# A change to a kernel

A Trainium2 kernel in raw Bass. Each change is traced through the code before it is run; then its result is given, and at the end why.

## The inputs

From the reference program:

~~~python
kernel_name = 'mk_macaron_d2_jaxref_r8_8c9dd1'
~~~

The reference program's inputs, by name, type and shape:

~~~text
L0_attn_x: float32 [4, 512, 128]
L0_attn_W_qkv: float32 [128, 3072]
L0_attn_RF: float32 [16, 64, 64]
L0_attn_W_out: float32 [1024, 128]
L0_attn_b_out: float32 [128]
L0_ffn_w_gate: float32 [16, 128]
L0_ffn_w1_e: float32 [16, 64, 128]
L0_ffn_w3_e: float32 [16, 64, 128]
L0_ffn_w2_e: float32 [16, 128, 64]
L0_ffn_w1_s: float32 [128, 128]
L0_ffn_w3_s: float32 [128, 128]
L0_ffn_w2_s: float32 [128, 128]
L1_attn_w_qkv: float32 [128, 3072]
L1_attn_w_o: float32 [1024, 128]
L1_attn_log_p: float32 [16, 1, 1]
L1_attn_log_a: float32 [16, 1, 1]
L1_attn_w1: float32 [32, 32]
L1_attn_b1: float32 [32]
L1_attn_w2: float32 [32, 16]
L1_attn_b2: float32 [16]
L1_ffn_Wg: float32 [128, 512]
L1_ffn_bg: float32 [512]
L1_ffn_Wu: float32 [128, 512]
L1_ffn_bu: float32 [512]
L1_ffn_Wd: float32 [512, 128]
L1_ffn_bd: float32 [128]
L1_ffn_Wq: float32 [128, 512]
L1_ffn_keys: float32 [4, 64, 2, 64]
L1_ffn_down_embed: float32 [512, 128]
L1_ffn_up_embed: float32 [512, 128]
~~~

## The kernel

This version passes the check below. Parts that the changes do not touch are left out, as marked.

~~~python
from contextlib import ExitStack
from concourse import bass, mybir
F32 = mybir.dt.float32
F16 = mybir.dt.float16
BF16 = mybir.dt.bfloat16
ALU = mybir.AluOpType
ACT = mybir.ActivationFunctionType
AX_X = mybir.AxisListType.X
class Lane:
    def __init__(self, sem):
        self.sem = sem
        self.items = []
        self.n = 0
    def add(self, fn, after=(), mark=True):
        self.items.append((fn, tuple(after), mark))
        if mark:
            self.n += 1
        return (self.sem, self.n)
    def issue(self, eng):
        seen = {}
        for fn, after, mark in self.items:
# ... lines 22 to 28 left out
class Slot:
    def __init__(self, ap):
        self.ap = ap
        self.free = []
    def take(self):
        waits, self.free = self.free, []
        return waits
class Ring:
    def __init__(self, slots):
        self.slots = slots
        self.i = 0
    def next(self):
        s = self.slots[self.i % len(self.slots)]
        self.i += 1
        return s
def build(nc, t, out):
    with ExitStack() as ctx:
        def sb(name, shape, dt=F32):
            return ctx.enter_context(nc.sbuf_tensor(name, shape, dt))
        def sem(name):
            return ctx.enter_context(nc.semaphore(name))
        pe, act, dve, pool, sp = (Lane(sem(n)) for n in ("s_pe", "s_act", "s_dve", "s_pool", "s_sp"))
        PS = [Slot(ctx.enter_context(nc.psum_tensor(f"ps{i}", [128, 512], F32))) for i in range(8)]
        x = sb("x", [128, 16, 128])
        xth = sb("xth", [128, 2048], F16)
        xtl = sb("xtl", [128, 2048], F16)
        idf = sb("idf", [128, 128])
        idb = sb("idb", [128, 128], BF16)
        ones = sb("ones", [128, 128])
        tri = sb("tri", [128, 4, 4])
        small = sb("small", [128, 1024])
        park = sb("park", [128, 4096])
# ... lines 61 to 66 left out
        parked = nc.dram_tensor("parked", (128, 3072), F32, kind="Internal").ap()
# ... lines 68 to 92 left out
        wg_h, wg_l = r0(16, F16), r0(16, F16)
# ... lines 94 to 102 left out
        def wk(a, n, dt=F32):
            assert a + n <= NW
            v = work[:, a:a + n]
            return v if dt == F32 else v.bitcast(dt)
        ctb = wk(23000, 1024, BF16)[0:48, :]
        def mm(o_, l, r, start, stop, after=(), mark=False):
            return pe.add(lambda e: e.matmul(o_, l, r, start=start, stop=stop), after, mark)
        def tp(o_, i_, ident, after=(), mark=False):
            return pe.add(lambda e: e.transpose(o_, i_, ident), after, mark)
        def af(o_, i_, f, after=(), **kw):
            return act.add(lambda e: e.activation(o_, i_, f, **kw), after)
        def tt(lane, o_, a, b, op, after=()):
            return lane.add(lambda e: e.tensor_tensor(o_, a, b, op), after)
        def ts(lane, o_, a, s1, s2, op0, op1=None, after=()):
            if op1 is None:
                return lane.add(lambda e: e.tensor_scalar(o_, a, s1, None, op0), after)
            return lane.add(lambda e: e.tensor_scalar(o_, a, s1, s2, op0, op1), after)
        def stt(o_, a, s, b, op0, op1, after=(), **kw):
            return dve.add(lambda e: e.scalar_tensor_tensor(out=o_, in0=a, scalar=s, in1=b, op0=op0, op1=op1, **kw),
                           after)
        def cp(lane, o_, i_, after=()):
            return lane.add(lambda e: e.tensor_copy(o_, i_), after)
        def red(o_, i_, op, after=()):
            return dve.add(lambda e: e.tensor_reduce(o_, i_, AX_X, op), after)
        def ms(lane, o_, v, after=()):
            return lane.add(lambda e: e.memset(o_, v), after)
        loads = {}
        def load(key, dst, src, after=(), lane=sp):
            if key not in loads:
                loads[key] = [sem(f"l_{key}"), 0]
            s = loads[key]
            s[1] += 16
            sm = s[0]
            lane.add(lambda e: e.dma_start(dst, src).then_inc(sm, 16), after, False)
        def got(key):
            return (loads[key][0], loads[key][1])
# ... lines 139 to 142 left out
        st = 14000
# ... lines 144 to 178 left out
        load("dst", scr[:, 1152:1280], t["w1d"])
        load("dst", scr[0:64, 1280:1408], t["w1k"])
        k_ones = ms(dve, ones[:, :], 1.0)
        k_idb = cp(dve, idb[:, :], idf[:, :], [got("id")])
        k_idh = cp(dve, idh[:, :], idf[:, :], [got("id")])
        k_idf = got("id")
        k_sel = cp(dve, sel.rearrange("p b n -> p (b n)"), wk(23000, 1024)[0:48, :], [got("cst")])
        def split(hi, lo, src, after, lane):
            a = af(hi, src, ACT.Copy, after)
            return tt(lane, lo, src, hi, ALU.subtract, [a, *after])
        k_gate = split(wg_h, wg_l, s_gate, [got("w13")], dve)
        k_w13 = split(w13_h, w13_l, s_w13, [got("w13")], dve)
        k_wv = split(wv_h, wv_l, s_wv, [got("a0")], pool)
        k_gu = split(wgu_h, wgu_l, s_gu, [got("f1")], pool)
        k_de = split(de_h, de_l, s_de, [got("f1")], pool)
        def fold(dst_h, dst_l, lefts, rights, n, after, ring):
            done = []
            for q in range(n):
                bk = ring.next()
# ... lines 198 to 202 left out
                a = af(h, bk.ap[:, :], ACT.Copy, [m])
                d = tt(dve, l, bk.ap[:, :], h, ALU.subtract, [a, m])
                bk.free = [d]
                done.append(d)
            return done[-1]
# ... lines 208 to 252 stand in the diff
            mm(o_, wh, xtl[:, s_], False, False)
            return mm(o_, wl, xth[:, s_], False, True, mark=mark)
        def proj_n(o_, wh, wl, i, after, mark=True):
            s_ = slice(128 * i, 128 * i + 128)
            mm(o_, xth[:, s_], wh, True, False, after)
            mm(o_, xth[:, s_], wl, False, False)
            return mm(o_, xtl[:, s_], wh, False, True, mark=mark)
        spl = small[:, 192:576].bitcast(BF16).rearrange("p (t k e) -> p t k e", t=16, k=3)
        rem = small[:, 576:832].rearrange("p (t e) -> p t e", t=16)
        ct_free = []
        def spread(src, tiles, after, bk):
            nonlocal ct_free
            r = slice(tiles[0], tiles[-1] + 1)
            a = cp(dve, spl[:, r, 0, :], src, after)
            b = tt(dve, rem[:, r, :], src, spl[:, r, 0, :], ALU.subtract, [a, *after])
            a = cp(dve, spl[:, r, 1, :], rem[:, r, :], [b])
            b = tt(dve, spl[:, r, 2, :], rem[:, r, :], spl[:, r, 1, :], ALU.subtract, [a])
            done = []
            for q in range(len(tiles) // 4):
                w = bk.take()
                v = bk.ap[0:48, 0:256].bitcast(BF16)
                for j in range(4):
                    i = tiles[4 * q + j]
                    m = tp(v[:, 128 * j:128 * j + 128], spl[:, i, :, :].rearrange("p k e -> p (k e)"), idb[:, :],
                           [b, k_idb, *w], j == 3)
                s_ = slice(128 * tiles[4 * q], 128 * tiles[4 * q] + 512)
                d = cp(dve, ctb[:, s_], v, [m, *ct_free])
                bk.free = [d]
# ... lines 281 to 312 stand in the diff
            d = tt(dve, g2, A1[:, :, :, 0], A1[:, :, :, 1], ALU.min, [a])
# ... lines 314 to 343 stand in the diff
                hs = H[c % 2]
                hw = hs.take()
                done = []
                for b_ in range(9):
                    g_, u_ = gr.next(), ur.next()
                    mg = proj_t(g_.ap[:, :], w13_h[:, 128 * b_:128 * b_ + 128], w13_l[:, 128 * b_:128 * b_ + 128], c,
                                [xt[c], k_w13, *g_.take()])
                    n = 1152 + 128 * b_
                    mu = proj_t(u_.ap[:, :], w13_h[:, n:n + 128], w13_l[:, n:n + 128], c, u_.take())
                    sg = SG.next()
                    z = af(sg.ap, g_.ap[:, :], ACT.Silu, [mg, *sg.take(), *work_free])
                    g_.free = [z]
                    if b_ == 8:
                        f = tt(dve, hs.ap[:, b_, :], sg.ap, u_.ap[:, :], ALU.mult, [z, mu, *hw, *work_free])
                        sg.free = [f]
                        u_.free = [f]
                    else:
                        k_ = cr.next()
                        mc = mm(k_.ap[:, :], sel[:, b_, :], ctb[:, 512 * c:512 * c + 512], True, True,
                                [ct[c], k_sel, *k_.take()], True)
                        hu = HU.next()
                        y = tt(dve, hu.ap, sg.ap, u_.ap[:, :], ALU.mult, [z, mu, *hu.take(), *work_free])
                        sg.free = [y]
                        u_.free = [y]
                        f = tt(dve, hs.ap[:, b_, :], hu.ap, k_.ap[:, :], ALU.mult, [y, mc, *hw])
                        hu.free = [f]
                        k_.free = [f]
                    done.append(f)
                return done[-1]
            def down(c, h_done):
                bk = PS[6]
                w = bk.take()
                for j in range(4):
                    for b_ in range(9):
                        m = mm(bk.ap[:, 128 * j:128 * j + 128], H[c % 2].ap[:, b_, 128 * j:128 * j + 128], w2[:, b_, :],
                               b_ == 0, b_ == 8, [h_done, got("w2"), *w], j == 3 and b_ == 8)
                H[c % 2].free = [m]
                xv = x[:, 4 * c:4 * c + 4, :].rearrange("p t d -> p (t d)")
# ... lines 382 to 387 stand in the diff
                if c < 4:
# ... lines 389 to 399 stand in the diff
            KVT = wk(12288, 1024).rearrange("p (b n) -> p b n", b=8)
# ... lines 401 to 407 stand in the diff
            ring = Ring([PS[0], PS[1], PS[2], PS[3]])
            kw_free, kv_free, pk_free, pq_free, nr_free, ks_free = [], [z1], [], [], [], [z1]
            for c in range(4):
                ev, evp = [], []
                for j in range(4):
                    for n in range(2):
                        s_ = slice(512 * n, 512 * n + 512)
                        bk = ring.next()
                        m = proj_n(bk.ap[:, :], wkr_h[:, s_], wkr_l[:, s_], 4 * c + j, [xt[c], k_fold0, *bk.take()])
                        a = af(PK[:, j, s_], bk.ap[:, :], ACT.Relu, [m, *pk_free, *work_free])
                        bk.free = [a]
                        bk = ring.next()
                        m = proj_n(bk.ap[:, :], wv_h[:, s_], wv_l[:, s_], 4 * c + j, [k_wv, *bk.take()])
                        b = cp(dve, VV[:, j, s_], bk.ap[:, :], [m, *pk_free, *work_free])
# ... lines 422 to 424 left out
                for p in range(8):
                    bk = ring.next()
                    m = proj_t(bk.ap[:, :], wq_h[:, 128 * p:128 * p + 128], wq_l[:, 128 * p:128 * p + 128], c,
                               bk.take())
                    if p % 2:
                        a = af(PQ[:, p, :], bk.ap[:, :], ACT.Relu, [m, *pq_free, *work_free])
                    else:
                        a = ts(dve, PQ[:, p, :], bk.ap[:, :], 0.0, None, ALU.max, after=[m, *pq_free, *work_free])
                    bk.free = [a]
                    pq.append(a)
                kb = PS[5]
# ... lines 436 to 470 left out
                for q in range(2):
                    bk = PS[6 + q]
                    w = bk.take()
                    for u in range(4):
                        p = 4 * q + u
                        m = mm(bk.ap[:, 128 * u:128 * u + 128], KVT[:, p, :], wout[:, p, :], True, True,
                               [kd[q], got("a0"), *w], u == 3)
                    b = af(KW[:, 4 * q:4 * q + 4, :].rearrange("p b n -> p (b n)"), bk.ap[:, :], ACT.Copy,
                           [m, *kw_free])
                    bk.free = [b]
                    kw.append(b)
                kv_free = [m]
                ct = spread(NR, list(range(4 * c, 4 * c + 4)), [a], PS[5])
                nr_free = [ct[0]]
                for p in range(8):
                    bk = ring.next()
                    m = mm(bk.ap[:, :], sel[:, p, :], ctb[:, 512 * c:512 * c + 512], True, True,
                           [ct[0], *bk.take()], True)
                    b = tt(dve, PQ[:, p, :], PQ[:, p, :], bk.ap[:, :], ALU.mult, [m, pq[p]])
                    bk.free = [b]
                ct_free = [m]
                bk = PS[4]
                w = bk.take()
                for j in range(4):
                    o_ = bk.ap[:, 128 * j:128 * j + 128]
                    mm(o_, ones[0:1, :], rows[0:1, 0:128], True, False, [got("f1"), *w])
                    for p in range(8):
                        m = mm(o_, PQ[:, p, 128 * j:128 * j + 128], KW[:, p, :], False, p == 7, [b, *kw],
                               j == 3 and p == 7)
                pq_free = [m]
                kw_free = [m]
                xv = x[:, 4 * c:4 * c + 4, :].rearrange("p t d -> p (t d)")
# ... lines 503 to 512 stand in the diff
            SM = Ring([Slot(wk(17408 + 512 * i, 512)) for i in range(2)])
            DD = Ring([Slot(wk(18432 + 2048 * i, 2048)) for i in range(1)])
# ... lines 515 to 522 stand in the diff
                bk = tr.next()
                w = bk.take()
                for q in range(4):
                    m = tp(bk.ap[:, 128 * q:128 * q + 128], pp.ap[:, 128 * q:128 * q + 128], idf[:, :], [f, *w], q == 3)
                pp.free = [m]
                a = af(PT[:, :, 128 * i:128 * i + 128], bk.ap[:, :].rearrange("p (b n) -> p b n", b=4), ACT.Copy,
# ... lines 529 to 535 stand in the diff
                a = af(sm.ap, bk.ap[:, :], ACT.Copy, [m, *sm.take(), *work_free])
                bk.free = [a]
                sv = sm.ap.rearrange("p (s h k) -> p s h k", s=2, h=4)
                tk = TK.next()
                w = [*tk.take(), *work_free]
                top = tk.ap[:, 0:64].rearrange("p (s h k) -> p s h k", s=2, h=4)
# ... lines 542 to 548 left out
                dd = DD.next()
                Dv = dd.ap.rearrange("p (h x y) -> p h x y", h=4, x=8)
                xb = sv[:, 0, :, 0:8].unsqueeze(3).to_broadcast([128, 4, 8, 64])
                yb = sv[:, 1, :, :].unsqueeze(2).to_broadcast([128, 4, 8, 64])
                dw = [a, *dd.take(), *work_free]
                dh = [tt(pool, Dv[:, h_], xb[:, h_], yb[:, h_], ALU.add, dw) for h_ in range(4)]
                for s_ in range(2):
                    for h_ in range(4):
                        b = dve.add(lambda e, s_=s_, h_=h_, top=top, sv=sv: e.max(top[:, s_, h_, :], sv[:, s_, h_, :]),
                                    [a, *w])
                b = tt(dve, cb, top[:, 0].unsqueeze(3).to_broadcast([128, 4, 8, 8]),
                       top[:, 1].unsqueeze(2).to_broadcast([128, 4, 8, 8]), ALU.add, [b])
                for h_ in range(4):
                    b = dve.add(lambda e, h_=h_, v8=v8, cbf=cbf: e.max(v8[:, h_, :], cbf[:, h_, :]), [b])
                n_ = ts(dve, nm, v8[:, :, 0], -1.0, None, ALU.mult, after=[b])
                b = tt(dve, e8, v8, nm.unsqueeze(2).to_broadcast([128, 4, 8]), ALU.add, [n_])
                z = af(tk.ap[:, 352:384], tk.ap[:, 352:384], ACT.Exp, [b])
                es = []
                for h_ in range(4):
                    ee = EE.next()
                    y = af(ee.ap, dd.ap[:, 512 * h_:512 * h_ + 512], ACT.Exp, [dh[h_], n_, *ee.take(), *work_free],
                           bias=nm[:, h_:h_ + 1])
                    es.append((ee, y))
                    if h_ == 0:
                        b = red(zz, e8, ALU.add, [z])
                        rz = dve.add(lambda e, zz=zz: e.reciprocal(zz, zz), [b])
                        pp = PP.next()
                        pw = [*pp.take(), *work_free]
                    f = stt(ee.ap, dd.ap[:, 512 * h_:512 * h_ + 512], v8[:, h_, 7:8], ee.ap, ALU.is_ge, ALU.mult,
                            [y])
                    if h_ == 0:
                        p_ = ts(dve, pp.ap, ee.ap, zz[:, 0:1], None, ALU.mult, after=[f, rz, *pw])
                    elif h_ < 3:
                        p_ = stt(pp.ap, ee.ap, zz[:, h_:h_ + 1], pp.ap, ALU.mult, ALU.add, [f, p_])
                    else:
                        p_ = stt(pp.ap, ee.ap, zz[:, h_:h_ + 1], pp.ap, ALU.mult, ALU.add, [f, p_], accum_out=acc)
                    ee.free = [p_]
                dd.free = [f]
                f = ts(dve, pp.ap[:, 511:512], pp.ap[:, 511:512], acc, 4.0, ALU.subtract, ALU.add, [p_])
# ... lines 588 to 597 stand in the diff
                hw = [*hs.take(), *work_free]
                for b_ in range(4):
                    g_, u_ = gr.next(), ur.next()
                    n = 128 * b_
                    mg = proj_t(g_.ap[:, :], wgu_h[:, n:n + 128], wgu_l[:, n:n + 128], c, [xt[c], k_gu, *g_.take()])
                    mu = proj_t(u_.ap[:, :], wgu_h[:, 512 + n:640 + n], wgu_l[:, 512 + n:640 + n], c, u_.take())
                    sg = SG.next()
                    z = af(sg.ap, g_.ap[:, :], ACT.Silu, [mg, got("f1"), *sg.take(), *work_free],
                           bias=bgu[:, b_:b_ + 1])
                    g_.free = [z]
                    f = stt(hs.ap[:, b_, :], u_.ap[:, :], bgu[:, 4 + b_:5 + b_], sg.ap, ALU.add, ALU.mult,
                            [z, mu, *hw])
                    sg.free = [f]
                    u_.free = [f]
                for b_ in range(4):
                    g_ = gr.next()
                    n = 128 * b_
                    mg = proj_t(g_.ap[:, :], de_h[:, n:n + 128], de_l[:, n:n + 128], c, [k_de, *g_.take()])
                    sg = SG.next()
                    z = af(sg.ap, g_.ap[:, :], ACT.Silu, [mg, *sg.take(), *work_free])
                    g_.free = [z]
                    f = tt(dve, hs.ap[:, 4 + b_, :], PT[:, b_, 512 * c:512 * c + 512], sg.ap, ALU.mult,
                           [z, ptd[4 * c + 3], *hw])
                    sg.free = [f]
                return f
            def down(c, h_done):
                bk = PS[6]
                w = bk.take()
                for j in range(4):
                    o_ = bk.ap[:, 128 * j:128 * j + 128]
                    mm(o_, ones[0:1, :], rows[0:1, 128:256], True, False, [got("f1"), k_ones, *w])
                    for b_ in range(8):
                        m = mm(o_, HF[c % 2].ap[:, b_, 128 * j:128 * j + 128], wdue[:, b_, :], False, b_ == 7,
                               [h_done, k_fold1], j == 3 and b_ == 7)
                HF[c % 2].free = [m]
                xv = x[:, 4 * c:4 * c + 4, :].rearrange("p t d -> p (t d)")
# ... lines 634 to 648 stand in the diff
            z = af(pa[:, 0:2], pa[:, 0:2], ACT.Exp, w)
            z = af(pab[:, :, :], pab[:, :, :], ACT.Exp, w)
            z = af(pa[:, 0:2], pa[:, 0:2], ACT.Ln, [z], bias=1.0)
            z = af(pab[:, :, :], pab[:, :, :], ACT.Ln, [z], bias=1.0)
            a = af(kt, kt, ACT.Ln, [z, *w], scale=pa[:, 1:2], bias=1.0)
            n0 = ts(dve, pa[:, 2:3], pa[:, 0:1], -1.0, None, ALU.mult, after=[z])
            n1 = ts(dve, pab[:, 0, :], pab[:, 0, :], -1.0, None, ALU.mult, after=[z])
            k1 = ts(dve, kt, kt, pa[:, 2:3], None, ALU.mult, after=[a, n0])
            d = tt(dve, w1k[0:64, :], w1k[0:64, :], w1d[0:64, :], ALU.subtract, w)
            h = af(ws_h[:, :], w1d, ACT.Copy, w)
            e = tt(dve, ws_l[:, :], w1d, ws_h[:, :], ALU.subtract, [h])
            done = [e]
            for bk, r in ((PS[4], slice(0, 512)), (PS[6], slice(512, 640))):
                v = bk.ap[:, 0:r.stop - r.start]
                m = mm(v, w1k[0:64, :], kt[0:64, r], True, True, [d, k1, *bk.take()], True)
                h = af(ct_h[:, r], v, ACT.Copy, [m])
                e = tt(dve, ct_l[:, r], v, ct_h[:, r], ALU.subtract, [h, m])
                bk.free = [e]
                done.append(e)
            bk = PS[5]
            m = mm(bk.ap[:, 0:1], w1d[64:128, :], b2r[64:128, :], True, True, [*w, *bk.take()], True)
            e = tt(dve, b1c[:, :], b1c[:, :], bk.ap[:, 0:1], ALU.subtract, [m])
            bk.free = [e]
            done.append(e)
            for h in range(16):
                a = af(kn[:, h, :], dn, ACT.Ln, [z, *w, *reg0_free], scale=pab[:, 1, h:h + 1], bias=1.0)
# ... lines 675 to 682 stand in the diff
            VX = [(vx[:, i, 0], vx[:, i, 1]) for i in range(2)]
            VX += [tuple(wk(16384 + 1040 * i + 520 * j, 520, F16).rearrange("p (h d) -> p h d", h=16)
                         for j in range(2)) for i in range(2)]
            TB = Ring([Slot(wk(18464 + 256 * i, 256, F16)) for i in range(4)])
            HL = Ring([Slot(v.rearrange("p (g s n) -> p g s n", g=8, s=2))
                       for v in (wk(19488, 512, F16), wk(20000, 512, F16), half(3072, 1024), half(3584, 1024))])
            GB = Ring([Slot(wk(20512 + 512 * i, 512)) for i in range(4)])
            PB = Ring([Slot(park[:, 512 * i:512 * i + 512]) for i in range(4)])
            TP = Ring([Slot(v) for v in (wk(22560, 512, F16), half(2048, 1024), half(2560, 1024))])
            mxc = wk(23072, 256).rearrange("p (h q) -> p h q", h=16)
            OO = wk(23584, 1024)
            dummy = small[:, 864:865]
# ... lines 695 to 701 stand in the diff
            qk_ring = Ring([PS[0], PS[1]])
            tr = Ring([PS[2], PS[3]])
            gr = Ring([PS[4], PS[5]])
            pv_ring = Ring([PS[6], PS[7], PS[5]])
# ... lines 706 to 712 stand in the diff
            def project_qk(c, b0, b1, turning, on):
                def step(p, off, hi, lo, b0, b1, lane):
                    n = off + 128 * p
                    m0 = proj_t(b0.ap[:, :], wa_h[:, n:n + 128], wa_l[:, n:n + 128], c, [xt[c], *k_wa, *b0.take()])
                    n += 1024
                    m1 = proj_t(b1.ap[:, :], wa_h[:, n:n + 128], wa_l[:, n:n + 128], c, b1.take())
                    ra, rb = turning.next(), turning.next()
                    a = tt(dve, ra.ap, b0.ap[:, :], cs[:, 0, :], ALU.mult, [m0, got("a1"), *ra.take()])
                    b = tt(dve, rb.ap, b1.ap[:, :], cs[:, 1, :], ALU.mult, [m1, *rb.take()])
# ... lines 722 to 725 left out
                    h = af(hi[:, p, :], ra.ap, ACT.Copy, [q_, *st["qt"], *wf])
                    l = tt(lane, lo[:, p, :], ra.ap, hi[:, p, :], ALU.subtract, [h, q_, *st["qt"], *wf])
                    ra.free = [l]
                    st["q"][lane.sem.name] = l
                i = 0
                for p in range(8):
                    for off, hi, lo in ((0, QH, QL), (2048, KH, KL)):
                        r = (p, off, hi, lo, b0.next(), b1.next(), on[i % len(on)])
                        i += 1
                        yield lambda r=r: step(*r)
            def project_v(c):
                pr = Ring([PS[0], PS[1]])
                for j in range(4):
                    for n in range(2):
                        bk = pr.next()
                        s_ = slice(4096 + 512 * n, 4096 + 512 * n + 512)
# ... lines 742 to 750 left out
            def score(u, h):
                J, i0 = u.J, u.i0
# ... lines 753 to 761 left out
            def add_bias(u):
                J = u.J
# ... lines 764 to 791 left out
            def hidden_mix(u, h, m):
                def out_(g):
                    bk, w, k, gb, z = m
# ... lines 795 to 797 left out
                if h:
                    q, k, tb, ready = h
# ... lines 800 to 813 left out
                if h:
                    tb.free = [e]
                    gb = GB.next()
# ... lines 817 to 869 left out
            def window(u, nxt, fill):
                J, it, c = u.J, u.it, u.c
# ... lines 872 to 930 left out
            def halves(bk, tb, J, m):
                h = af(tb.ap[:, 0:J], bk.ap[:, 0:J], ACT.Copy, [m, *tb.take()])
                l = tt(dve, tb.ap[:, 512:512 + J], bk.ap[:, 0:J], tb.ap[:, 0:J], ALU.subtract, [h, m])
                bk.free = [l]
                return l
            def project_out(u):
                c, it = u.c, u.it
                tbs = []
                def turned(q):
                    b = u.b
                    bk, tb = tr.next(), TP.next()
                    w = bk.take()
                    for i in range(4):
                        n = 512 * q + 128 * i
                        m = tp(bk.ap[:, 128 * i:128 * i + 128], OO[:, n:n + 128], ident, [b, *w], i == 3)
                    tbs.append((tb, halves(bk, tb, 512, m)))
                    st["oo"] = [m]
                def product():
                    bk = PS[7]
                    w = bk.take()
                    o_ = bk.ap[:, 0:128]
                    for q in range(2):
                        tb, a = tbs[q]
                        for i in range(4):
                            n, r = 128 * i, slice(512 * q + 128 * i, 512 * q + 128 * i + 128)
                            mm(o_, tb.ap[:, 512 + n:640 + n], wo_h[:, r], q == 0 and i == 0, False, [a, *k_wa, *w])
                            mm(o_, tb.ap[:, n:n + 128], wo_h[:, r], False, False)
                            m = mm(o_, tb.ap[:, n:n + 128], wo_l[:, r], False, q == 1 and i == 3, mark=i == 3)
                        tb.free = [m]
                    xv = x[:, 4 * c + it, :]
                    f = tt(dve, xv, o_, xv, ALU.add, [m])
# ... lines 962 to 967 stand in the diff
                u.c, u.it, u.i0, u.J = c, it, 128 * it, 128 * (it + 1)
                u.scores = []
                u.FL = FA[:, 0:16 * u.J]
                u.F = u.FL.rearrange("p (a h b) -> p a h b", h=16, b=4)
                return u
            units = [unit(c, it) for c in range(4) for it in range(4)]
            for f in project_qk(0, Ring([PS[0], PS[1]]), Ring([PS[4], PS[5]]), Ring(PB.slots + GB.slots), [dve, pool]):
# ... lines 975 to 980 left out
            for u, nxt in zip(units, [*units[1:], None]):
                if u.it == 3 and u.c < 3:
                    for f in project_qk(u.c + 1, Ring([PS[6]]), Ring([PS[7]]), PB, [pool]):
                        fill[-1:-1] = [f, lambda: None]
                mlp(u, nxt, fill)
                fill = window(u, nxt, fill)
                if nxt and nxt.it == 0:
                    project_v(nxt.c)
# ... lines 989 to 997 stand in the diff
        fold(wq_h, wq_l, [s_qk[:, p, :] for p in range(8)], [s_rf[:, p, :] for p in range(8)], 2, [k_rf], fr)
        k_fold0 = fold(wkr_h, wkr_l, [s_qk[:, 8 + p, :] for p in range(8)], [s_rf[:, p, :] for p in range(8)], 2,
# ... lines 1000 to 1006 stand in the diff
            s_ = stage.next()
            load(f"wa{i}", s_.ap, t["wa"][:, 1024 * i:1024 * i + 1024], [k_fold1, k_fold0, k_de, k_gu, k_wv])
            k_wa.append(split(wa_h[:, 1024 * i:1024 * i + 1024], wa_l[:, 1024 * i:1024 * i + 1024], s_.ap,
                              [got(f"wa{i}")], pool))
        s_ = stage.next()
# ... lines 1012 to 1033 stand in the diff
            sp.add(lambda e, c=c: e.dma_start(od[:, 4 * c:4 * c + 4, :], x[:, 4 * c:4 * c + 4, :]).then_inc(s_out, 16),
                   xr[c], False)
        sp.add(lambda e: e.wait_ge(s_out, 64), (), False)
        block = ctx.enter_context(nc.Block())
        @block.sync
        def _(e):
# ... lines 1040 to 1130 left out
~~~

## The check

Each version is built for the chip and then run in the instruction-level simulator with its race detector on. The run must end, and the outputs must be finite and agree with the reference within bounds. A version can fail by a data race, a semaphore race, a deadlock, NaN or inf, wrong values, a read of memory that it has not written, or a refusal by the build. The simulator fills memory that was never written with NaN and refuses most reads of bytes that still belong to an earlier tile. The race detector takes semaphore waits and drains, with what follows from them, as order. Queue order serves between TensorE's matmuls and transposes, except in the row-tile case below; on another engine it does not order a compute instruction's write after an earlier compute instruction's read, whatever the distance. It also counts as data races, when nothing orders them, two engines on one PSUM bank and 32-partition quadrant, reads included; two matmuls from different row tiles of one tiling mode into one bank and quadrant; and two Pool instructions in which different Q7 cores both read or both write the same 16 partitions, the cores being counted from each operand's start partition. A wait on an engine's compute instruction covers its earlier compute instructions. Most reads of SBUF or PSUM bytes last written under another tensor's name are refused, padding included.

## Change 1, to the kernel above

~~~diff
--- before.py
+++ after.py
@@ -208,45 +208,39 @@
         mv = small[:, 0:32].rearrange("p (t s) -> p t s", s=2)
         rs = small[:, 32:96].rearrange("p (k t) -> p k t", t=16)
         bst = small[:, 96:192].rearrange("p (t s) -> p t s", s=6)
-        XH = [Slot(park[:, 3072 + 512 * i:3584 + 512 * i].rearrange("p (t d) -> p t d", t=4)) for i in range(2)]
+        XH = [Slot(park[:, 3072 + 512 * i:3584 + 512 * i]) for i in range(2)]
         xh_ring = Ring(XH)
-        xt_free = []
         EPS = 1e-5
-        def layernorm(x_ready, banks):
-            nonlocal xt_free
-            xt_wait, xt_free = xt_free, []
-            done = []
-            ring = Ring(banks)
-            for c in range(4):
-                r = slice(4 * c, 4 * c + 4)
-                for i in range(4 * c, 4 * c + 4):
-                    b = dve.add(lambda e, i=i: e.bn_stats(bst[:, i, :], x[:, i, :]), x_ready[c])
-                for i in range(4 * c, 4 * c + 4):
-                    a = dve.add(lambda e, i=i: e.bn_aggr(mv[:, i, :], bst[:, i, :]), [b])
-                v = ts(dve, rs[:, 0, r], mv[:, r, 1], EPS, None, ALU.add, after=[a])
-                s = af(rs[:, 1, r], rs[:, 0, r], ACT.Sqrt, [v])
-                i0 = dve.add(lambda e, r=r: e.reciprocal(rs[:, 2, r], rs[:, 1, r]), [s])
-                n1 = tt(dve, rs[:, 1, r], rs[:, 2, r], rs[:, 2, r], ALU.mult, [i0])
-                n2 = tt(dve, rs[:, 1, r], rs[:, 1, r], rs[:, 0, r], ALU.mult, [n1])
-                n3 = ts(dve, rs[:, 1, r], rs[:, 1, r], -0.5, 1.5, ALU.mult, ALU.add, [n2])
-                n4 = tt(dve, rs[:, 2, r], rs[:, 2, r], rs[:, 1, r], ALU.mult, [n3])
-                xs = xh_ring.next()
-                w = xs.take()
-                for j in range(4):
-                    i = 4 * c + j
-                    h = ts(dve, xs.ap[:, j, :], x[:, i, :], mv[:, i, 0:1], rs[:, 2, i:i + 1], ALU.subtract,
-                           ALU.mult, [n4, *w])
-                bk = ring.next()
-                w = bk.take()
-                for j in range(4):
-                    m = tp(bk.ap[:, 128 * j:128 * j + 128], xs.ap[:, j, :], idf[:, :], [h, k_idf, *w], j == 3)
-                xs.free = [m]
-                s_ = slice(512 * c, 512 * c + 512)
-                a = af(xth[:, s_], bk.ap[:, :], ACT.Copy, [m, *xt_wait])
-                d = tt(dve, xtl[:, s_], bk.ap[:, :], xth[:, s_], ALU.subtract, [a, m, *xt_wait])
-                bk.free = [d]
-                done.append(d)
-            return done
+        def layernorm(c, ready, xt_wait, xs, bk):
+            r = slice(4 * c, 4 * c + 4)
+            for i in range(4 * c, 4 * c + 4):
+                b = dve.add(lambda e, i=i: e.bn_stats(bst[:, i, :], x[:, i, :]), ready)
+            for i in range(4 * c, 4 * c + 4):
+                a = dve.add(lambda e, i=i: e.bn_aggr(mv[:, i, :], bst[:, i, :]), [b])
+            v = ts(dve, rs[:, 0, r], mv[:, r, 1], EPS, None, ALU.add, after=[a])
+            s_ = af(rs[:, 1, r], rs[:, 0, r], ACT.Sqrt, [v])
+            i0 = dve.add(lambda e: e.reciprocal(rs[:, 2, r], rs[:, 1, r]), [s_])
+            n1 = tt(dve, rs[:, 1, r], rs[:, 2, r], rs[:, 2, r], ALU.mult, [i0])
+            n2 = tt(dve, rs[:, 1, r], rs[:, 1, r], rs[:, 0, r], ALU.mult, [n1, v])
+            n3 = ts(dve, rs[:, 1, r], rs[:, 1, r], -0.5, 1.5, ALU.mult, ALU.add, [n2])
+            n4 = tt(dve, rs[:, 2, r], rs[:, 2, r], rs[:, 1, r], ALU.mult, [n3])
+            xv = xs.ap[:, 0:512].rearrange("p (t d) -> p t d", t=4)
+            w = xs.take()
+            for j in range(4):
+                i = 4 * c + j
+                h = ts(dve, xv[:, j, :], x[:, i, :], mv[:, i, 0:1], rs[:, 2, i:i + 1], ALU.subtract,
+                       ALU.mult, [n4, *w])
+            w = bk.take()
+            for j in range(4):
+                m = tp(bk.ap[:, 128 * j:128 * j + 128], xv[:, j, :], idf[:, :], [h, k_idf, *w], j == 3)
+            xs.free = [m]
+            s_ = slice(512 * c, 512 * c + 512)
+            a = af(xth[:, s_], bk.ap[:, :], ACT.Copy, [m, *xt_wait])
+            d = tt(dve, xtl[:, s_], bk.ap[:, :], xth[:, s_], ALU.subtract, [a, m, *xt_wait])
+            bk.free = [d]
+            return d
+        def norm_only(c, ready, xt_wait, xs, bk):
+            return (layernorm(c, ready, xt_wait, xs, bk),)
         def proj_t(o_, wh, wl, c, after, mark=True):
             s_ = slice(512 * c, 512 * c + 512)
             mm(o_, wh, xth[:, s_], True, False, after)
@@ -281,32 +275,27 @@
                 done.append(d)
             ct_free = []
             return done
-        def ffn0(x_ready):
-            nonlocal ct_free, xt_free
-            H = [Slot(wk(4608 * i, 4608).rearrange("p (b n) -> p b n", b=9)) for i in range(2)]
-            SG = Ring([Slot(wk(9216 + 512 * i, 512)) for i in range(3)])
-            HU = Ring([Slot(wk(10752 + 512 * i, 512)) for i in range(3)])
-            xt = layernorm(x_ready, [PS[7], PS[6]])
-            G = wk(12288, 1600)
-            S = G[:, 0:256].rearrange("p (t e) -> p t e", t=16)
-            S4 = G[:, 0:256].rearrange("p (t g e) -> p t g e", t=16, g=4)
-            A1 = G[:, 256:384].rearrange("p (t g e) -> p t g e", t=16, g=4)
-            A2 = G[:, 384:512].rearrange("p (t g e) -> p t g e", t=16, g=4)
-            g1 = G[:, 512:576].rearrange("p (t g) -> p t g", t=16)
-            g2 = G[:, 576:640].rearrange("p (t g) -> p t g", t=16)
-            g3 = G[:, 640:704].rearrange("p (t g) -> p t g", t=16)
-            q1 = G[:, 704:960].rearrange("p (t g e) -> p t g e", t=16, g=4)
-            q2 = G[:, 960:1216].rearrange("p (t g e) -> p t g e", t=16, g=4)
-            q2f = G[:, 960:1216].rearrange("p (t e) -> p t e", t=16)
-            q1f = G[:, 704:960].rearrange("p (t e) -> p t e", t=16)
-            m8 = G[:, 1216:1344].rearrange("p (t e) -> p t e", t=16)
-            w1_ = G[:, 1344:1360]
-            gb = PS[5]
-            w = gb.take()
-            for i in range(16):
-                m = proj_n(gb.ap[:, 16 * i:16 * i + 16], wg_h, wg_l, i, [xt[i // 4], k_gate, *w], i == 15)
-            z = af(G[:, 0:256], gb.ap[:, 0:256], ACT.Sigmoid, [m, *work_free])
-            gb.free = [z]
+        G = wk(24024, 400)
+        S = G[:, 0:64].rearrange("p (t e) -> p t e", t=4)
+        S4 = G[:, 0:64].rearrange("p (t g e) -> p t g e", t=4, g=4)
+        A1 = G[:, 64:96].rearrange("p (t g e) -> p t g e", t=4, g=4)
+        A2 = G[:, 96:128].rearrange("p (t g e) -> p t g e", t=4, g=4)
+        g1, g2, g3 = (G[:, 128 + 16 * i:144 + 16 * i].rearrange("p (t g) -> p t g", t=4) for i in range(3))
+        q1 = G[:, 176:240].rearrange("p (t g e) -> p t g e", t=4, g=4)
+        q2 = G[:, 240:304].rearrange("p (t g e) -> p t g e", t=4, g=4)
+        q2f = G[:, 240:304].rearrange("p (t e) -> p t e", t=4)
+        q1f = G[:, 176:240].rearrange("p (t e) -> p t e", t=4)
+        m8 = G[:, 304:336].rearrange("p (t e) -> p t e", t=4)
+        w1_ = G[:, 336:340]
+        gate_free = []
+        def norm_and_route(c, ready, xt_wait, xs, bk):
+            nonlocal gate_free
+            xt = layernorm(c, ready, xt_wait, xs, bk)
+            w = bk.take()
+            for i in range(4):
+                m = proj_n(bk.ap[:, 16 * i:16 * i + 16], wg_h, wg_l, 4 * c + i, [xt, k_gate, *w], i == 3)
+            z = af(G[:, 0:64], bk.ap[:, 0:64], ACT.Sigmoid, [m, *gate_free, *work_free])
+            bk.free = [z]
             a = tt(dve, A1, S4[:, :, :, 0:2], S4[:, :, :, 2:4], ALU.max, [z])
             b = tt(dve, A2, S4[:, :, :, 0:2], S4[:, :, :, 2:4], ALU.min, [z])
             c_ = tt(dve, g1, A1[:, :, :, 0], A1[:, :, :, 1], ALU.max, [a])
@@ -314,30 +303,38 @@
             f = tt(dve, g3, A2[:, :, :, 0], A2[:, :, :, 1], ALU.max, [b])
             f = tt(dve, g2, g2, g3, ALU.max, [d, f])
             f = tt(dve, g1, g1, g2, ALU.add, [c_, f])
-            other = g1.unsqueeze(2).to_broadcast([128, 16, 4, 4])
-            own = g1.unsqueeze(3).to_broadcast([128, 16, 4, 4])
+            other = g1.unsqueeze(2).to_broadcast([128, 4, 4, 4])
+            own = g1.unsqueeze(3).to_broadcast([128, 4, 4, 4])
             a = tt(dve, q1, other, own, ALU.is_gt, [f])
             b = tt(dve, q2, other, own, ALU.is_equal, [f])
-            trb = tri[:, :, :].unsqueeze(1).to_broadcast([128, 16, 4, 4])
+            trb = tri[:, :, :].unsqueeze(1).to_broadcast([128, 4, 4, 4])
             b = tt(dve, q2, q2, trb, ALU.mult, [b, got("cst")])
             b = tt(dve, q1, q1, q2, ALU.add, [a, b])
             b = red(g2, q1, ALU.add, [b])
             b = ts(dve, g2, g2, 1.5, None, ALU.is_lt, after=[b])
-            al = g2.unsqueeze(3).to_broadcast([128, 16, 4, 4])
+            al = g2.unsqueeze(3).to_broadcast([128, 4, 4, 4])
             a = tt(dve, q1, S4, al, ALU.mult, [b])
             b = ts(dve, g3, g2, -1.0, None, ALU.add, after=[b])
-            am = g3.unsqueeze(3).to_broadcast([128, 16, 4, 4])
+            am = g3.unsqueeze(3).to_broadcast([128, 4, 4, 4])
             a = tt(dve, q1, q1, am, ALU.add, [a, b])
-            for i in range(16):
+            for i in range(4):
                 b = dve.add(lambda e, i=i: e.max(m8[:, i, :], q1f[:, i, :]), [a])
-            thr = m8[:, :, 3:4].to_broadcast([128, 16, 16])
+            thr = m8[:, :, 3:4].to_broadcast([128, 4, 16])
             b = tt(dve, q2f, q1f, thr, ALU.is_ge, [b])
             b = tt(dve, q2f, q2f, S, ALU.mult, [b])
             a = red(w1_, q2f, ALU.add, [b])
             a = ts(dve, w1_, w1_, 1e-6, None, ALU.add, after=[a])
             a = dve.add(lambda e: e.reciprocal(w1_, w1_), [a])
-            a = tt(dve, q2f, q2f, w1_.unsqueeze(2).to_broadcast([128, 16, 16]), ALU.mult, [a, b])
-            ct = spread(q2f, list(range(16)), [a], PS[7])
+            a = tt(dve, q2f, q2f, w1_.unsqueeze(2).to_broadcast([128, 4, 16]), ALU.mult, [a, b])
+            ct = spread(q2f, list(range(4 * c, 4 * c + 4)), [a], bk)
+            gate_free = ct
+            return xt, ct[0]
+        def ffn0(prep, after):
+            nonlocal ct_free
+            xt, ct = [p_[0] for p_ in prep], [p_[1] for p_ in prep]
+            H = [Slot(wk(4608 * i, 4608).rearrange("p (b n) -> p b n", b=9)) for i in range(2)]
+            SG = Ring([Slot(wk(9216 + 512 * i, 512)) for i in range(3)])
+            HU = Ring([Slot(wk(10752 + 512 * i, 512)) for i in range(3)])
             gr, ur, cr = Ring([PS[0], PS[1]]), Ring([PS[2], PS[3]]), Ring([PS[4], PS[5]])
             x_done = []
             def up(c):
@@ -382,6 +379,7 @@
                 f = stt(xv, bk.ap[:, :], 0.5, xv, ALU.mult, ALU.add, [m])
                 bk.free = [f]
                 x_done.append([f])
+                after(c, [f], [m], xh_ring.next(), PS[7])
                 return m
             hd = [None] * 4
             for c in range(5):
@@ -389,11 +387,10 @@
                     hd[c] = up(c)
                 if c > 0:
                     m = down(c - 1, hd[c - 1])
-            xt_free = [m]
-            ct_free = [m]
             return x_done, [m, x_done[-1][0]]
-        def attn0(x_ready):
-            nonlocal ct_free, xt_free
+        def attn0(xt, after):
+            nonlocal ct_free
+            xt = [p_[0] for p_ in xt]
             PK = wk(0, 4096).rearrange("p (t n) -> p t n", t=4)
             VV = wk(4096, 4096).rearrange("p (t n) -> p t n", t=4)
             PQ = wk(8192, 4096).rearrange("p (b n) -> p b n", b=8)
@@ -401,7 +398,6 @@
             KW = wk(13312, 1024).rearrange("p (b n) -> p b n", b=8)
             KS = wk(14336, 16).rearrange("p (b n) -> p b n", b=8)
             NR = wk(14352, 64).rearrange("p (t e) -> p t e", t=4)
-            xt = layernorm(x_ready, [PS[7], PS[6]])
             z1 = ms(dve, KVT, 0.0, work_free)
             z1 = ms(dve, KS, 0.0, work_free)
             x_done = []
@@ -503,10 +499,10 @@
                 f = tt(dve, xv, bk.ap[:, :], xv, ALU.add, [m])
                 bk.free = [f]
                 x_done.append([f])
-            xt_free = [m]
+                after(c, [f], [m], xh_ring.next(), PS[7])
             return x_done, [m, f]
-        def ffn1(x_ready):
-            nonlocal xt_free
+        def ffn1(xt, after):
+            xt = [p_[0] for p_ in xt]
             PT = wk(0, 8192).rearrange("p (b n) -> p b n", b=4)
             HF = [Slot(wk(8192 + 4096 * i, 4096).rearrange("p (b n) -> p b n", b=8)) for i in range(2)]
             SG = Ring([Slot(wk(16384 + 512 * i, 512)) for i in range(2)])
@@ -515,8 +511,7 @@
             EE = Ring([Slot(wk(20480 + 512 * i, 512)) for i in range(3)])
             PP = Ring([Slot(wk(22016 + 512 * i, 512)) for i in range(2)])
             TK = Ring([Slot(wk(23040 + 400 * i, 400)) for i in range(2)])
-            xt = layernorm(x_ready, [PS[7], PS[6]])
-            sr, tr = Ring([PS[0], PS[1]]), Ring([PS[2], PS[3]])
+            sr, tr = Ring([PS[4]]), Ring([PS[2], PS[3]])
             ptd = []
             pend = []
             def back(i, pp, f):
@@ -529,7 +524,7 @@
                        [m, *work_free])
                 bk.free = [a]
                 ptd.append(a)
-            for i in range(16):
+            def experts(i):
                 bk = sr.next()
                 m = proj_n(bk.ap[:, :], wk_h[:, :], wk_l[:, :], i, [xt[i // 4], k_fold1, *bk.take()])
                 sm = SM.next()
@@ -588,10 +583,8 @@
                 tk.free = [f]
                 sm.free = [f, dh[3]]
                 pend.append((i, pp, f))
-                if len(pend) > 1:
-                    back(*pend.pop(0))
-            back(*pend.pop(0))
-            gr, ur = Ring([PS[0], PS[1]]), Ring([PS[4], PS[5]])
+                return dh[3]
+            gr, ur = Ring([PS[0], PS[1]]), Ring([PS[5]])
             x_done = []
             def up(c):
                 hs = HF[c % 2]
@@ -634,15 +627,26 @@
                 f = stt(xv, bk.ap[:, :], 0.5, xv, ALU.mult, ALU.add, [m])
                 bk.free = [f]
                 x_done.append([f])
+                after(c, [f], [m], xh_ring.next(), PS[7])
                 return m
             hd = [None] * 4
-            for c in range(5):
+            for c in range(6):
                 if c < 4:
-                    hd[c] = up(c)
-                if c > 0:
-                    m = down(c - 1, hd[c - 1])
-            xt_free = [m]
-            return x_done, [m, x_done[-1][0], dh[3]]
+                    for j in range(4):
+                        dh = experts(4 * c + j)
+                        if len(pend) > 1:
+                            back(*pend.pop(0))
+                        if j == 0 and c > 1:
+                            m = down(c - 2, hd[c - 2])
+                    if c == 3:
+                        back(*pend.pop(0))
+                elif c == 4:
+                    m = down(2, hd[2])
+                if 0 < c < 5:
+                    hd[c - 1] = up(c - 1)
+                if c == 5:
+                    m = down(3, hd[3])
+            return x_done, [m, x_done[-1][0], dh]
         def tables1(w):
             w = [*w, got("a1"), got("dst")]
             kt, dn, w1d, w1k = (scr[:, a:b] for a, b in ((0, 640), (640, 1152), (1152, 1280), (1280, 1408)))
@@ -675,8 +679,8 @@
                 k2 = ts(pool, kn[:, h, :], kn[:, h, :], pab[:, 0, h:h + 1], b2b[:, h:h + 1], ALU.mult, ALU.add,
                         [a, n1])
             return [*done, k2]
-        def attn1(x_ready):
-            nonlocal xt_free
+        def attn1(xt, x_ready, after):
+            xt = [p_[0] for p_ in xt]
             FA = wk(0, 8192)
             QH, QL, KH, KL = (wk(8192 + 2048 * i, 2048, F16).rearrange("p (b n) -> p b n", b=8) for i in range(4))
             vx = scr[:, :].bitcast(F16).rearrange("p (i s h d) -> p i s h d", i=2, s=2, h=16)
@@ -695,7 +699,6 @@
             z0 = [ms(dve, dummy, 0.0)]
             mx = small[:, 832:848]
             rd = small[:, 848:864]
-            xt = layernorm(x_ready, [PS[7], PS[6]])
             for v in VX:
                 ms(dve, v[0][:, :, 64:65], 1.0, work_free)
                 v1 = ms(dve, v[1][:, :, 64:65], 0.0, work_free)
@@ -706,7 +709,7 @@
             sc_ring = Ring([PS[4], PS[0], PS[1]])
             wf = [*work_free, *tabs]
             for b_ in PB.slots + HL.slots + TP.slots + GB.slots:
-                b_.free = [*xt, *x_ready[3], *wf]
+                b_.free = [*xt, *x_ready, *wf]
             ident = idf[:, :]
             st = {"qt": [], "vx": [], "oo": [], "mx": [], "mc": [], "v": None, "q": {}, "f": [[]] * 16}
             x_done = [[] for _ in range(4)]
@@ -962,6 +965,8 @@
                     bk.free = [f]
                     x_done[c].append(f)
                     u.end = [m, f]
+                    if it == 3:
+                        after(c, [f], [m], PB.next(), tr.next())
                 return [lambda: turned(0), lambda: turned(1), product]
             def unit(c, it):
                 u = Unit()
@@ -989,9 +994,7 @@
             for f in fill:
                 f()
             prev = u
-            m_v = st["v"]
-            xt_free = [m_v]
-            return x_done, prev.end
+            return u.end
         work_free, reg0_free = [], []
         k_rf = got("a0")
         fr = Ring([PS[1], PS[2]])
@@ -1000,7 +1003,14 @@
                        [k_rf], fr)
         k_fold1 = fold(wk_h, wk_l, [s_wqT[:, p, :] for p in range(4)], [s_key[:, p, :] for p in range(4)], 1,
                        [got("f1")], fr)
-        xr, free = ffn0([[got(f"x{c}")] for c in range(4)])
+        def following(kind):
+            marks = []
+            return marks, lambda *a: marks.append(kind(*a))
+        p0, hook = following(norm_and_route)
+        for c in range(4):
+            hook(c, [got(f"x{c}")], [], xh_ring.next(), PS[6 + c % 2])
+        p1, hook = following(norm_only)
+        xr, free = ffn0(p0, hook)
         k_wa = []
         stage = Ring([Slot(wk(16400 + 1024 * i, 1024)) for i in range(6)])
         for i in range(5):
@@ -1012,22 +1022,26 @@
         load("wo", s_.ap, t["wo"], [k_fold1, k_fold0, k_de, k_gu, k_wv])
         k_wa.append(split(wo_h[:, :], wo_l[:, :], s_.ap, [got("wo")], pool))
         work_free = free
-        xr, free = attn0(xr)
+        p2, hook = following(norm_and_route)
+        xr, free = attn0(p1, hook)
         work_free = free
-        xr, free = ffn0(xr)
+        p3, hook = following(norm_only)
+        xr, free = ffn0(p2, hook)
         work_free = [*free, *k_wa]
         reg0_free = free
         tabs = tables1([])
-        xr, free = ffn1(xr)
+        p4, hook = following(norm_only)
+        xr, free = ffn1(p3, hook)
         work_free = free
         s_park = sem("s_park")
         sp.add(lambda e: e.dma_start(parked, park[:, 0:3072]).then_inc(s_park, 16), [k_gu, k_de, k_fold1, got("f1")],
                False)
-        xr, free = attn1([[*w_, (s_park, 16)] for w_ in xr])
+        p5, hook = following(norm_only)
+        free = attn1(p4, [(s_park, 16)], hook)
         work_free = free
-        load("back", park[:, 0:3072], parked, [(s_park, 16), *free])
+        load("back", park[:, 0:3072], parked, [(s_park, 16), *free, p5[3][0]])
         k_gu = k_de = k_fold1 = got("back")
-        xr, free = ffn1(xr)
+        xr, free = ffn1(p5, lambda *a: None)
         od = out.rearrange("b (q p) d -> p (b q) d", p=128)
         s_out = sem("s_out")
         for c in range(4):
~~~

### Trace

1. The hunks in order.
 - Hunk 1: XH slots become flat 512-column views of `park[:, 3072:4096]`. `layernorm` becomes per chunk, taking `ready`, `xt_wait`, `xs` and `bk`.
 - Hunk 2: routing moves from `ffn0` to `norm_and_route`, with `G = wk(24024, 400)`, `gate_free`, and `spread` on the passed bank.
 - Hunks 3-4: `ffn0.down` calls `after(..., xh_ring.next(), PS[7])`; `ct_free = [m]` and `xt_free` go.
 - Hunks 5-7: `attn0` takes ready marks and calls `after` once per chunk on PS[7].
 - Hunks 8-13: `ffn1` interleaves `experts`, `up` and `down`; `sr` is PS[4], `ur` is PS[5], and the hook uses PS[7].
 - Hunks 14-18: `attn1` takes marks, the PB frees use the flat `x_ready`, `product` calls the hook with `PB.next(), tr.next()`, and `u.end` is returned.
 - Hunks 19-20: driver with `following`; the `back` load also waits on `p5[3][0]`.

2. `layernorm(c, ...)`: is the early overwrite of xth safe? `a = af(xth[:, s_], ..., [m, *xt_wait])` has `xt_wait = [m]`, the last `down(c)` matmul. In `ffn0` PE order is up(0), up(1), down(0), up(2), down(1), up(3), down(2), down(3). Thus up(c) precedes down(c), and MATMULs complete in program order, as the Trainium skill's TensorE page states. In `attn0` the mark is the last PS[4] matmul of chunk c, after all of its `proj_n` and `proj_t`. Chunk c columns are read by nobody later in that layer.

3. Statistics buffers. `bn_stats` writes `bst[:, i, :]` after `ready=[f]`, a DVE mark later than the old DVE reads. `rs[:, 1, r]` is written by ACT after `v`, and its earlier DVE readers precede `v`. Scaling waits n4. The lambdas use `r` from their own call, so late evaluation sees the right slice. Writing x again in the next layer waits on a PE mark that itself came after this layer's xt marks, so the DVE reads of x are ordered.

4. G addresses. `ctb` covers 23000 to 24024, and G covers 24024 to 24424. `OO = wk(23584, 1024)` already reaches 24608 under the assertion in `wk`, so G fits. Inside G: S 0-64, A1 64-96, A2 96-128, g1 to g3 128-176, q1 176-240, q2 240-304, m8 304-336, w1 336-340. For four tiles the sizes 4*16, 4*4*2, 4*4 and 4*8 agree. The wa stages end at 16400 + 6*1024 = 22544. The initial staging starts at 14000; its lengths are in lines left out, and nothing printed shows it reaching 24024.

5. G reuse: could the next chunk's sigmoid overwrite S while the DVE reads it? `z` waits `gate_free = ct`, the last DVE copy of the previous spread, which covers all earlier DVE work. A1 and later writes follow z. Each element is written before its read, since the sigmoid fills 0:64 from four 16-column groups.

6. `spread` in attn0 is now followed by a second spread of the same tiles. At c=0, NR is spread into `ctb[:, 0:512]`, sel matmuls read it, and `ct_free = [m]`. The hook then writes the same columns after `[m, *ct_free]`. Its first write of `spl[:, r, 0, :]` carries only `after=[a]`. Does the earlier transpose still read spl? The chain is a, then z, then the gate matmul, which lies after that transpose on PE, so the wait covers it. `rem` is rewritten after a later DVE mark. At c=3 only columns 1536:2048 change.

7. `ct_free = [m]` was removed from `ffn0`. In attn0 c=0, `ct_free` is empty after p0's last spread. Can the copy into ctb overtake ffn0's sel matmuls? The copy waits its own transpose `m`, issued on PE after every ffn0 matmul; that wait covers them. The lost list is implied.

8. PS[7]. In attn0 the KW product uses `PS[6 + q]`, so q=1 shares PS[7]. It sets `bk.free = [b]`; layernorm takes that, then leaves d, the gate leaves z and the spread leaves its copy. The next chunk takes that copy. Every handover has a mark, so PE, ACT and DVE never meet in the bank. The four gate groups close one after another, so each clear of has_written bits harms no open sum. In ffn0 PS[0] to PS[6] belong to the layer and PS[7] to the hook.

9. `ffn1` schedule. c=0: experts 0-3, backs of 0-2. c=1: experts 4-7, then up(0) needs `ptd[3]`; backs through 6 exist. c=2: experts(8), down(0), experts 9-11, up(1) with `ptd[7]`. c=3: experts(12), down(1), the rest, the final back, then up(2). c=4: down(2), up(3) with `ptd[15]`. c=5: down(3). HF[0] is freed by down(0) before up(2) takes it; HF[1] by down(1) before up(3).

10. `ffn1` memory: the phases now overlap, so is anything aliased? PT 0-8192, HF 8192-16384, SG 16384-17408, SM to 18432, DD to 20480, EE to 22016, PP to 23040, TK to 23840: disjoint. Banks: gr 0 and 1, tr 2 and 3, sr 4, ur 5, down 6, hook 7. The one-slot rings are released within each trip. The hook overwrites xth chunk 0 after down(0), later on PE than experts 0-3 and up(0). Returned `dh` is the last Pool mark.

11. `attn1` start. PB, HL and TP slots get `[*xt, *x_ready, *wf]`: all four p4 marks plus `(s_park, 16)`. p4 used XH at park 3072:4096, which HL may overlay; each xt mark follows the transposes reading XH. Park 0:3072 is not overwritten before the parking read ends.

12. `attn1` hook. At it=3, `f` covers the x tiles of chunk c on DVE. `m` is after project_qk(c) and project_v(c): the product of (c,3) runs as fill of the following window or in the final flush. Scratch comes from PB, 512 fp32 columns, not XH. Could a PB or tr slot be taken but not yet released? Printed uses, `step` and `turned`, release ra and the tr bank within the same call; the release of rb and any uses in `mlp` and `window` are in lines left out. `u.end` is set before the hook and names the last unit after the flush.

13. Tail. `back` waits `free` and `p5[3][0]`; that DVE mark follows the ACT copy, hence the last transposes reading PB, and covers earlier chunks. Second `ffn1` begins experts with xt[0], while work writes wait `[m, f]` and wk matmuls wait `back`. `lambda *a: None` leaves the last x untouched, so the output DMA still waits xr.

14. Could the interleaving deadlock? Every wait names a mark already added, so program order is a valid completion order for all lanes. The DVE and ACT handshakes in the hook precede later PE work consistently.

15. Forecast: nothing printed leaves an unordered access or an unwritten read. The riskiest new access is the hook's writes to PB and the tr bank in attn1, closed by `w = xs.take()` and `w = bk.take()`, with residual doubt about the lines left out. The second spread over spl and ctb closes through `[m, *ct_free]` and the gate matmul. A pass is expected.

Verdict before the run: it passes the check (chance of passing: 82 in 100).

### Result

The version passed the check.

## Why change 1 passed

A near version failed with a data race:

~~~text
RaceCondition: Single-core race (core 0)
WRITE(park) without proper synchronization with prior op WRITE(park) that updates l_back to 16, but this WRITE only waited on l_back >= 0. The prior op is SDMA packets on HWDGE queue of SP (qSPDynamicHW) engines 0,1,2,3,4,5,6,7,8,9,10,11,12,13,14,15 (#40 on engine 0).
Prior Instruction I-98 :  SP DMACopy wait:S[s_dve]>=2991 out=[dt.float32@park_set:[[4096, 128], [1, 3072]]] in=[dt.float32@parked_set:[[3072, 128], [1, 3072]]] queue=qSPDynamicHW mode=Copy oob_is_err=True cce_op=AluOpType.bypass single_packet=False ant_dge_precooked=True  update:S[l_back]+=16
[cut]
~~~

From that version to this one:

~~~diff
--- before.py
+++ after.py
@@ -1040,5 +1040,5 @@
         free = attn1(p4, [(s_park, 16)], hook)
         work_free = free
-        load("back", park[:, 0:3072], parked, [(s_park, 16), *free])
+        load("back", park[:, 0:3072], parked, [(s_park, 16), *free, p5[3][0]])
         k_gu = k_de = k_fold1 = got("back")
         xr, free = ffn1(p5, lambda *a: None)
~~~

The place most easily broken is the `load("back", park[:, 0:3072], ...)` DMA. In `attn1`, `product` at `it == 3` now ends with `after(c, [f], [m], PB.next(), tr.next())`, so `layernorm` writes its normalised rows through `xv` into a PB slot. PB covers `park[:, 512 * i:512 * i + 512]` for four slots, columns 0 to 2048, inside the destination of that DMA.

`free` is `u.end`, which is `[m, f]` of the last unit, set before the hook runs. Those marks therefore precede the last hook's DVE writes and PE transposes on the slot. The added `p5[3][0]` is the returned `d` of chunk 3's `layernorm`: it follows the ACT copy, which waits on the transposes, which wait on the row writes. A wait on it covers earlier DVE work.

The near version lacked only that item. Its message reports the SP DMACopy, waiting `S[s_dve]>=2991`, and a later WRITE of `park` that waited on `l_back >= 0`. The printed part does not name the later instruction; it is likely the last hook's `ts` write into the PB slot. The deciding rule, from the check and the message, is that a DMA's write and a compute instruction's write to the same bytes need an order from semaphore waits or drains, with what follows from them, and neither access had one.

On a chip. No chip run of this version is shown, and a pass in the simulator leaves that open.

The trace in hindsight. Step 13 decided it: it names `p5[3][0]` and follows the mark back through the ACT copy to the transposes reading PB. Step 12 supplies the other half, that `u.end` is set before the hook. Step 15 names the same PB writes as the riskiest access but closes them with `xs.take()`, which orders only earlier users of the slot; the later DMA is closed by step 13's line. Step 1 miscounts the hunks: the diff has 18, so its hunks 19-20 do not exist and several of its labels are off, though what it says of the code holds. Steps 4, 12 and 15 rested partly on left-out lines: the initial staging lengths, and PB and tr uses in `mlp` and `window`. The pass settles those doubts for the simulator.

To carry over. When a hook adds work after the point where a layer's end marks are taken, check that each later DMA overwriting the hook's scratch also waits on a mark of the hook's last use.
